# A change to a kernel

A Trainium2 kernel in raw Bass. Each change is traced through the code before it is run; then its result is given, and at the end why.

## The inputs

From the reference program:

~~~python
kernel_name = 'mk_xattn_ffn_d1_seqx_r4_8832a4'
~~~

The reference program's inputs, by name, type and shape:

~~~text
x: float32 [16, 128, 256]
ctx_1024: float32 [16, 128, 256]
L0_xattn_w_q: float32 [256, 256]
L0_xattn_b_q: float32 [256]
L0_xattn_w_k: float32 [256, 256]
L0_xattn_b_k: float32 [256]
L0_xattn_w_v: float32 [256, 256]
L0_xattn_b_v: float32 [256]
L0_xattn_w_o: float32 [256, 256]
L0_xattn_b_o: float32 [256]
L0_ffn_W_fc: float32 [1024, 256]
L0_ffn_W_proj: float32 [256, 1024]
~~~

## The kernel

This version passes the check below. Parts that the changes do not touch are left out, as marked.

~~~python
import concourse.bass as bass
import numpy as np
from concourse import mybir
from contextlib import ExitStack
def layout():
    batches, seq, model, heads, ffn = 16, 128, 256, 16, 1024
    return batches, seq, model, heads, model // heads, ffn
def spikes_of(y, steps, beta, threshold):
    beta, threshold = np.float32(beta), np.float32(threshold)
    mem, count = np.float32(0.0), 0
    for _ in range(steps):
        reset = np.float32(mem > threshold)
        mem = beta * mem + y - reset * threshold
        count += int(mem > threshold)
    return count
def spike_levels(steps, beta, threshold):
    levels = []
    for j in range(steps):
        below = int(np.float32(0.0).view(np.int32))
        above = int(np.float32(steps * threshold).view(np.int32))
        while above - below > 1:
            middle = (below + above) // 2
            if spikes_of(np.int32(middle).view(np.float32), steps, beta, threshold) > j:
                above = middle
            else:
                below = middle
        levels.append(float(np.int32(below).view(np.float32)))
    return levels
def xattn_ffn_program(nc, x, ctx_t, wq_t, wk_t, wv_t, wo_t, wfc_t, wproj_t, qk_bias, b_v, b_o, out):
    F32, F32R = mybir.dt.float32, mybir.dt.float32r
    BF16, F16, I32 = mybir.dt.bfloat16, mybir.dt.float16, mybir.dt.int32
    ALU = mybir.AluOpType
    ACT = mybir.ActivationFunctionType
    AX = mybir.AxisListType
    B, S, D, H, DH, F = layout()
    P = 128
    GB = 2
    G = B // GB
    GT = GB * S
    C = D // P
    FC = F // P
    FI = FC // 2
    HQ = 4
    NQ = H // HQ
    GQ = GB * NQ
    PARTS = 3
    KINDS = 2
    PART_ROWS = [[0, 0, 0, 1, 1, 2], [0, 1, 2, 0, 1, 0]]
    BLOCKS = len(PART_ROWS[0])
    ROWS = BLOCKS * DH
    ROWS_M = ROWS + PARTS
    QKB = 3
    VB = 3
    PB = 3
    HBUF = 4
    VW = PARTS * DH + 1
    HB = H // 2
    STEPS, BETA, THRESHOLD = 5, 0.9, 1.0
    LEVELS = spike_levels(STEPS, BETA, THRESHOLD)
    EPS = 1e-5
    WARM_UP, WARM = 56, 8
    SCALE = DH ** -0.5
    T_S1, T_MAX, T_MSPLIT, T_MT = -8, -7, -4, -3
    T_ST, T_PLO, T_PV, T_OEV, T_OT, T_OP = 0, 1, 2, 6, 7, 8
    T_NORM1, T_CTX, T_XT = -22, -17, -20
    T_QK = [-13, -14]
    T_V, T_XB = -10, 3
    T_DEV2, T_NORM2, T_XT2 = 13, 14, 16
    T_G = [18, 20, 22, 24]
    T_H = [21, 23, 25, 27]
    T_Y, T_LIF, T_FIN = 27, [29, 30, 31, 32, 33], 34
    LEAD_NORM, LEAD_XT, LEAD_V = [0, -5, -4], [0, -5, -4], [0, 2]
    LEAD_QK, LEAD_V_C = [[0, 0], [0, 1]], [-2, 2]
    T_STATS1, T_DEV1, T_WV, T_WO = [-17, -5, -1, 4, 12, 20, 28], [-15, -4, 0, 7, 15, 23, 31], -15, -2
    STATS1_LOAD = [1, 2, 2, 3, 3, 3, 3]
    T_FC, T_PROJ = 0, 1
    PLO_DVE = (0, 2)
    def plo_on_dve(i):
        return i % NQ in PLO_DVE
    FILL = T_G[0] - T_S1 - 2
    FILL_GROUPS, T_AHEAD = 4, -6
    QUARTERS = range(min(T_NORM1, T_CTX), (G - 1) * GQ + T_FIN + 1)
    def at(u, start, step, count):
        i, rest = divmod(u - start, step)
        return i if rest == 0 and 0 <= i < count else None
    def group_at(u, start):
        return at(u, start, GQ, G)
    def lead_at(u, start, lead):
        for g in range(G):
            if u == start + GQ * g - (lead[g] if g < len(lead) else 0):
                return g
        return None
    def batch_at(u, start):
        return at(u, start, NQ, B)
    def quarter_at(u, start):
        return at(u, start, 1, B * NQ)
    ctx = ExitStack()
    with ctx:
        def sb(name, shape, dt):
            return ctx.enter_context(nc.sbuf_tensor(name, shape, dt))
        def pb(name, shape, dt):
            return ctx.enter_context(nc.psum_tensor(name, shape, dt))
        def sem(name):
            return ctx.enter_context(nc.semaphore(name))
        X = sb("X", [P, B, D], F32)
        xn = sb("xn", [P, GB, D], F32)
        xn2 = sb("xn2", [P, GB, D], F32)
        xt_hi = sb("xt_hi", [P, C, GT], F32R)
        xt_lo = sb("xt_lo", [P, C, GT], F32R)
        ctx_raw = sb("ctx_raw", [P, C, GT], F32)
        ctx_hi = sb("ctx_hi", [P, C, GT], F32R)
        ctx_lo = sb("ctx_lo", [P, C, GT], F32R)
        qk_rest = sb("qk_rest", [P, KINDS, C, GT], F32)
        parts = sb("parts", [P, KINDS, PARTS, C, GT], BF16)
        H8 = H // C
        K_first = sb("K_first", [P, C, GT], F32)
        Q_first = sb("Q_first", [P, H8, C, GT], F32)
        Q = sb("Q", [P, QKB, H, GT], BF16)
        K = sb("K", [P, QKB, H, GT], BF16)
        V = sb("V", [P, VB, GB, H, VW], BF16)
        v_rest = sb("v_rest", [P, GB, D], F32)
        row_max = sb("row_max", [P, 3, H], F32)
        m_rest = sb("m_rest", [P, H], F32)
        m_parts = sb("m_parts", [P, PARTS, H], BF16)
        m_rows = sb("m_rows", [PARTS * H, 2, S], BF16)
        prob = sb("prob", [P, PB, HQ * S], F32)
        prob_hi, prob_lo = prob[:, :, :].bitcast(BF16)[:, :, 1::2], prob[:, :, :].bitcast(F16)[:, :, 0::2]
        inv_sum = sb("inv_sum", [P, H], F32)
        att = sb("att", [P, D], F32)
        att_hi = sb("att_hi", [P, C, S], F32R)
        att_lo = sb("att_lo", [P, C, S], F32R)
        x2_hi = sb("x2_hi", [P, C, GT], F32R)
        x2_lo = sb("x2_lo", [P, C, GT], F32R)
        h_act = sb("h_act", [P, HBUF, 2, GT], F32)
        y_in = sb("y_in", [P, GB, D], F32)
        spikes = sb("spikes", [P, GB, D], F32)
        w_sizes = [("k", C, D), ("q", C, D), ("v", C, D), ("o", C, D), ("fc", C, F), ("proj", FC, D)]
        q_space = Q[:, QKB - 1, :, :].rearrange("p h t -> p (h t)").bitcast(F32)
        W_raw = {n: q_space[:, C * D * i:C * D * (i + 1)].rearrange("p (c w) -> p c w", c=C)
                 for i, (n, c, w) in enumerate(w_sizes[0:4])}
        W_raw.update({n: sb(f"w_{n}_raw", [P, c, w], F32)[:, :, :] for n, c, w in w_sizes[4:]})
        W_hi = {n: sb(f"w_{n}_hi", [P, c, w], F32R) for n, c, w in w_sizes[0:5]}
        W_lo = {n: sb(f"w_{n}_lo", [P, c, w], F32R) for n, c, w in w_sizes[0:5]}
        WS = 512
        W_SLICES = C * F // WS
        bias_qk = sb("bias_qk", [P, 2 * C], F32)
        of_head = sb("of_head", [P, H8], F32)
        bias_v = sb("bias_v", [P, C], F32)
        bias_v_wide = sb("bias_v_wide", [P, C, P], F32)
        bias_o = sb("bias_o", [P, D], F32)
        ident = sb("ident", [P, P], F32)
        ident_bf = sb("ident_bf", [P, P], BF16)
        stats = sb("stats", [P, 2, B, 6], F32)
        mean_var = sb("mean_var", [P, 2, B, 2], F32)
        var_eps = sb("var_eps", [P, 2, B], F32)
        exponent = sb("exponent", [P, B], F32)
        rstd = sb("rstd", [P, 2, B], F32)
        shift = sb("shift", [P, 2, B], F32)
        p_s = pb("p_s", [P, HQ, S], F32)
        p_st = pb("p_st", [P, HQ * S], F32)
        p_o = pb("p_o", [P, 2, 512], F32)
        p_t = pb("p_t", [P, 512], F32)
        p_g = pb("p_g", [P, 2, GT], F32)
        p_y = pb("p_y", [P, GB, D], F32)
        p_mm = pb("p_mm", [P, 512], F32)
        p_heads = p_o[:, :, 0:HB * VW].rearrange("p b (h d) -> p b h d", h=HB)
        att_heads = att[:, :].rearrange("p (b h d) -> p b h d", b=2, h=HB)
        inv_heads = inv_sum[:, :].rearrange("p (b h) -> p b h", b=2)
        p_t_bf = p_t[:, :].bitcast(BF16)
        p_v = p_mm[:, :].rearrange("p (k h d) -> p k h d", k=GB, h=H)
        def p_qk(kind, g, m):
            if kind == 0 and g < FILL_GROUPS:
                return p_y[:, m, :]
            return p_mm[:, GT * m:GT * (m + 1)]
        def y_bank(g, k):
            return p_mm[:, 0:D] if g == G - 1 and k else p_y[:, k, :]
        def scores(i):
            if i < FILL and i % 2:
                return p_g[:, :, :].rearrange("p j (h s) -> p (j h) s", s=S)
            return p_s[:, :, :]
        def scores_read(i):
            return i if i > FILL else i - 1
        x_in = [sem(f"x_in_{i}") for i in range(4)]
        ctx_in, w_in = sem("ctx_in"), {n: sem(f"w_in_{n}") for n, _, _ in w_sizes}
        of_head_done, zero_done = sem("of_head_done"), sem("zero_done")
        q_first_raw, q_first_done, k_first_done = sem("q_first_raw"), sem("q_first_done"), sem("k_first_done")
        bias_qk_in, bias_v_in, bias_o_in = sem("bias_qk_in"), sem("bias_v_in"), sem("bias_o_in")
        bias_wide_done, bias_product, bias_o_done = sem("bias_wide_done"), sem("bias_product"), sem("bias_o_done")
        w_hi_done = {n: sem(f"w_hi_{n}") for n, _, _ in w_sizes[0:5]}
        w_lo_done = {n: sem(f"w_lo_{n}") for n, _, _ in w_sizes[0:5]}
        ident_step, ident_done = sem("ident_step"), sem("ident_done")
        k_ones_done, k_ones_copied, v_ones_done = sem("k_ones_done"), sem("k_ones_copied"), sem("v_ones_done")
        norm_step = sem("norm_step")
        exponent_done, rstd_step, aggr1_done, aggr2_done = (sem(n) for n in ("exponent_done", "rstd_step", "aggr1_done", "aggr2_done"))
        msplit_step = sem("msplit_step")
        dev1_done, dev2_done = sem("dev1_done"), sem("dev2_done")
        xn_done, xt_done, xt_hi_done, xt_lo_done = (sem(n) for n in ("xn_done", "xt_done", "xt_hi_done", "xt_lo_done"))
        ctx_hi_done, ctx_lo_done = sem("ctx_hi_done"), sem("ctx_lo_done")
        qk_done, qk_a, qk_r, qk_b, qk_c, stacked = (
            [sem(n + k) for k in ("_q", "_k")] for n in ("done", "part_a", "rest", "part_b", "part_c", "stacked"))
        v_done, v_a, v_r, v_b, v_c = (sem(n) for n in ("v_done", "v_a", "v_r", "v_b", "v_c"))
        s_done, max_done, msplit_done = sem("s_done"), sem("max_done"), sem("msplit_done")
        mt_done, mcopy_done, mrow_in = sem("mt_done"), sem("mcopy_done"), sem("mrow_in")
        st_done, exp_done, plo_done, plo_pool_done, pv_done = (
            sem(n) for n in ("st_done", "exp_done", "plo_done", "plo_pool_done", "pv_done"))
        inv_done = sem("inv_done")
        o_read, att_done, ot_done, ot_hi, ot_lo = (sem(n) for n in ("o_read", "att_done", "ot_done", "ot_hi", "ot_lo"))
        o_done, xb_done, x1_done, stats2_done = (sem(n) for n in ("o_done", "xb_done", "x1_done", "stats2_done"))
        xn2_done, xt2_done, xt2_hi, xt2_lo = (sem(n) for n in ("xn2_done", "xt2_done", "xt2_hi", "xt2_lo"))
        relu_done = sem("relu_done")
        g_done, sq_done, h_done = (sem(n) for n in ("g_done", "sq_done", "h_done"))
        y_done, count_done, fin_done = (sem(n) for n in ("y_done", "count_done", "fin_done"))
        out_done = sem("out_done")
        def w_slice(w, n, s):
            whole = w[n] if w is W_raw else w[n][:, :, :]
            return whole.rearrange("p c w -> p (c w)")[:, WS * s:WS * (s + 1)]
        block = ctx.enter_context(nc.Block())
        @block.sync
        def _(sp):
            def load_w(n, w):
                sp.dma_start(W_raw[n], w.rearrange("(c p) w -> p c w", p=P)).then_inc(w_in[n], 16)
            def load_x(b0, b1, done):
                sp.dma_start(X[:, b0:b1, :], x[b0:b1, :, :].rearrange("b s d -> s b d")).then_inc(done, 16)
            def load_ctx(g):
                if g:
                    sp.wait_ge(ctx_hi_done, g)
                    sp.wait_ge(ctx_lo_done, g)
                sp.dma_start(ctx_raw[:, :, :], ctx_t[:, GT * g:GT * (g + 1)].rearrange("(c p) t -> p c t", p=P))\
                    .then_inc(ctx_in, 16)
# ... lines 230 to 245 left out
            for u in QUARTERS:
                n = batch_at(u, T_MT)
                if n:
                    sp.wait_ge(mcopy_done, n + 1)
# ... lines 250 to 276 left out
                if u == T_PROJ:
                    load_w("proj", wproj_t)
                g = group_at(u, T_FIN)
                if g is not None:
                    if g < G - 1:
# ... lines 282 to 290 left out
        def _(pool):
            msplit_steps = [0]
            def msplit_tick(ins):
                msplit_steps[0] += 1
                ins.then_inc(msplit_step, 1)
                pool.wait_ge(msplit_step, msplit_steps[0])
            rstd_steps = [0]
            def rstd_tick(ins):
                rstd_steps[0] += 1
                ins.then_inc(rstd_step, 1)
                pool.wait_ge(rstd_step, rstd_steps[0])
            def deviation(k, b0, b1, done):
                v, y, t = (a[:, k, b0:b1] for a in (var_eps, rstd, shift))
                rstd_tick(nc.gpsimd.tensor_scalar(v, mean_var[:, k, b0:b1, 1], EPS, None, ALU.add))
                rstd_tick(nc.gpsimd.tensor_tensor(y, v, exponent[:, 0:b1 - b0], ALU.pow))
                rstd_tick(nc.gpsimd.tensor_tensor(t, mean_var[:, k, b0:b1, 0], y, ALU.mult))
                nc.gpsimd.tensor_scalar(t, t, -1.0, None, ALU.mult).then_inc(done, 1)
            def ones_of_k():
                pool.wait_ge(v_ones_done, 1)
                rows = K[ROWS:ROWS_M, 0, :, :].rearrange("p h t -> p (h t)").bitcast(F32)
                two_ones = float(np.array([0x3f803f80], np.uint32).view(np.float32)[0])
                nc.gpsimd.memset(rows, two_ones).then_inc(k_ones_done, 1)
                pool.wait_ge(k_ones_done, 1)
# ... lines 314 to 323 left out
            for u in QUARTERS:
                i = quarter_at(u, T_PLO)
                if i is not None and not plo_on_dve(i):
                    pool.wait_ge(exp_done, i + 1)
                    nc.gpsimd.tensor_tensor(prob_lo[:, i % PB, :], prob[:, i % PB, :], prob_hi[:, i % PB, :],
                                            ALU.subtract).then_inc(plo_pool_done, 1)
                n = batch_at(u, T_MSPLIT)
                if n is not None:
                    pool.wait_ge(max_done, NQ * (n + 1))
# ... lines 333 to 336 left out
                    msplit_tick(nc.gpsimd.tensor_scalar(m_parts[:, 0, :], m_rest[:, :], 1.0, None, ALU.mult))
                    msplit_tick(nc.gpsimd.tensor_tensor(m_rest[:, :], m_rest[:, :], m_parts[:, 0, :], ALU.subtract))
                    msplit_tick(nc.gpsimd.tensor_scalar(m_parts[:, 1, :], m_rest[:, :], 1.0, None, ALU.mult))
                    nc.gpsimd.tensor_tensor(m_parts[:, 2, :], m_rest[:, :], m_parts[:, 1, :],
                                            ALU.subtract).then_inc(msplit_done, 1)
                g = group_at(u, T_CTX + 1)
                if g is not None and g != 1:
# ... lines 344 to 346 left out
                    nc.gpsimd.tensor_tensor(ctx_lo[:, :, :], ctx_raw[:, :, :], ctx_hi[:, :, :].bitcast(F32),
                                            ALU.subtract).then_inc(ctx_lo_done, 1)
                g = lead_at(u, T_V + 3, LEAD_V_C)
                if g is not None:
# ... lines 351 to 354 left out
                    nc.gpsimd.tensor_tensor(V[:, g % VB, :, :, 2 * DH:3 * DH], rest,
                                            V[:, g % VB, :, :, DH:2 * DH], ALU.subtract).then_inc(v_c, 1)
                g = group_at(u, T_XB)
                if g is not None:
# ... lines 359 to 364 left out
                for kind in range(KINDS):
                    g = lead_at(u, T_QK[kind] + 2, LEAD_QK[kind])
                    if g:
                        pool.wait_ge(qk_b[kind], g)
                        nc.gpsimd.tensor_tensor(parts[:, kind, 2, :, :], qk_rest[:, kind, :, :],
                                                parts[:, kind, 1, :, :], ALU.subtract).then_inc(qk_c[kind], 1)
                for g in range(1, G):
                    if u == T_DEV1[g - 1]:
                        pool.wait_ge(aggr1_done, GB * (g + 1))
                        deviation(0, GB * g, GB * (g + 1), dev1_done)
                g = group_at(u, T_DEV2)
                if g is not None:
                    pool.wait_ge(aggr2_done, GB * (g + 1))
                    deviation(1, GB * g, GB * (g + 1), dev2_done)
        @block.scalar
        def _(act):
            def copy(dst, src):
                return nc.scalar.activation(dst, src, ACT.Copy)
            def split_hi(n, s):
                act.wait_ge(w_in[n], 16)
                copy(w_slice(W_hi, n, s), w_slice(W_raw, n, s)).then_inc(w_hi_done[n], 1)
            def normalise(dst, k, b, done):
                nc.scalar.activation(dst, X[:, b, :], ACT.Identity, bias=shift[:, k, b:b + 1],
                                     scale=rstd[:, k, b:b + 1]).then_inc(done, 1)
# ... lines 389 to 391 left out
            for u in QUARTERS:
# ... lines 393 to 398 left out
                for j in range(FI):
                    g = group_at(u, T_G[j] + 1)
                    if g is not None:
                        i = FI * g + j
                        act.wait_ge(relu_done, i + 1)
                        nc.scalar.activation(h_act[:, i % HBUF, :, :], h_act[:, i % HBUF, :, :],
                                             ACT.Square).then_inc(sq_done, 1)
                g = group_at(u, T_Y)
                if g is not None and g < G - 1:
                    act.wait_ge(h_done, FI * (g + 1))
# ... lines 409 to 417 left out
                if g is not None:
                    act.wait_ge(v_r, g + 1)
                    copy(V[:, g % VB, :, :, DH:2 * DH], v_rest[:, :, :].rearrange("p k (h d) -> p k h d", h=H))\
                        .then_inc(v_b, 1)
                n = batch_at(u, T_OT)
                if n is not None:
                    act.wait_ge(ot_done, n + 1)
                    if n:
                        act.wait_ge(o_done, n)
                    copy(att_hi[:, :, :], p_t[:, 0:D].rearrange("p (c s) -> p c s", c=C)).then_inc(ot_hi, 1)
                for j in range(FI):
                    g = group_at(u, T_G[j])
                    if g is not None:
                        i = FI * g + j
# ... lines 432 to 453 left out
                        for m in range(C):
                            nc.scalar.activation(parts[:, kind, 0, m, :], p_qk(kind, g, m), ACT.Identity,
                                                 bias=bias_qk[:, C * kind + m:C * kind + m + 1]).then_inc(qk_a[kind], 1)
                g = lead_at(u, T_V, LEAD_V)
                if g is not None:
                    act.wait_ge(v_done, g + 1)
                    if g >= VB:
                        act.wait_ge(pv_done, GQ * (g - VB + 1))
                    copy(V[:, g % VB, :, :, 0:DH], p_v).then_inc(v_a, 1)
                g = group_at(u, T_XT2)
                if g is not None:
                    act.wait_ge(xt2_done, g + 1)
                    if g:
                        act.wait_ge(g_done, FI * g)
                    copy(x2_hi[:, :, :], p_t[:, :].rearrange("p (c t) -> p c t", c=C)).then_inc(xt2_hi, 1)
                g = lead_at(u, T_XT, LEAD_XT)
                if g is not None:
                    act.wait_ge(xt_done, g + 1)
                    if g:
                        act.wait_ge(qk_done[0], g)
                    copy(xt_hi[:, :, :], p_t[:, :].rearrange("p (c t) -> p c t", c=C)).then_inc(xt_hi_done, 1)
                n = batch_at(u, T_MT)
                if n is not None:
                    act.wait_ge(mt_done, n + 1)
                    if n >= 2:
                        act.wait_ge(mrow_in, 16 * (n - 1))
                    copy(m_rows[:, n % 2, :], p_t_bf[0:PARTS * H, 0:S]).then_inc(mcopy_done, 1)
                    if n == 0:
                        act.wait_ge(mcopy_done, n + 1)
                        act.dma_start(Q[ROWS:ROWS_M, 0, :, S * n:S * (n + 1)], m_rows[:, n % 2, :]).then_inc(mrow_in, 16)
                g = lead_at(u, T_NORM1, LEAD_NORM)
                if g is not None:
                    act.wait_ge(dev1_done, g + 1)
                    if g:
                        act.wait_ge(xt_done, g)
                    for k in range(GB):
                        normalise(xn[:, k, :], 0, GB * g + k, xn_done)
                g = group_at(u, T_NORM2)
                if g is not None:
                    act.wait_ge(dev2_done, g + 1)
                    if g:
                        act.wait_ge(xt2_done, g)
                    for k in range(GB):
                        normalise(xn2[:, k, :], 1, GB * g + k, xn2_done)
                if u == T_WO:
                    split_hi("o", 0)
                if T_FC <= u < T_FC + W_SLICES:
                    split_hi("fc", u - T_FC)
                if u == T_NORM1:
                    split_hi("q", 0)
                if u == T_WV:
                    split_hi("v", 0)
        @block.vector
        def _(dve):
            norm_steps = [0]
            def norm_tick(ins):
                norm_steps[0] += 1
                ins.then_inc(norm_step, 1)
            def norm_settle():
                if norm_steps[0]:
                    dve.wait_ge(norm_step, norm_steps[0])
            def split_lo(n, s):
                dve.wait_ge(w_hi_done[n], s + 1)
                nc.vector.tensor_tensor(w_slice(W_lo, n, s), w_slice(W_raw, n, s),
                                        w_slice(W_hi, n, s).bitcast(F32), ALU.subtract).then_inc(w_lo_done[n], 1)
            def statistics(b0, b1):
                for b in range(b0, b1):
                    norm_tick(nc.vector.bn_stats(stats[:, 0, b, :], X[:, b, :]))
            def aggregate(b0, b1):
                norm_settle()
                for b in range(b0, b1):
                    nc.vector.bn_aggr(mean_var[:, 0, b, :], stats[:, 0, b, :]).then_inc(aggr1_done, 1)
            def count_spikes(u):
                for t in range(STEPS):
                    g = group_at(u, T_LIF[t])
                    if g is None or g == G - 1:
                        continue
                    if t:
                        dve.wait_ge(count_done, STEPS * g + t)
                        ins = nc.vector.scalar_tensor_tensor(out=spikes[:, :, :], in0=y_in[:, :, :], scalar=LEVELS[t],
                                                             in1=spikes[:, :, :], op0=ALU.is_gt, op1=ALU.add)
                    else:
                        dve.wait_ge(y_done, g + 1)
                        if g:
                            dve.wait_ge(fin_done, g)
                        ins = nc.vector.tensor_scalar(spikes[:, :, :], y_in[:, :, :], LEVELS[t], None, ALU.is_gt)
                    ins.then_inc(count_done, 1)
            def finish_batch(k):
                counted = STEPS * (G - 1 + k)
                ys, ss, xs = y_bank(G - 1, k), spikes[:, k, :], X[:, GB * (G - 1) + k, :]
                dve.wait_ge(h_done, FI * G + k)
                if k == 0:
                    dve.wait_ge(fin_done, G - 1)
                nc.vector.tensor_scalar(ss, ys, LEVELS[0], None, ALU.is_gt).then_inc(count_done, 1)
                for t in range(1, STEPS):
                    dve.wait_ge(count_done, counted + t)
                    nc.vector.scalar_tensor_tensor(out=ss, in0=ys, scalar=LEVELS[t], in1=ss,
                                                   op0=ALU.is_gt, op1=ALU.add).then_inc(count_done, 1)
                dve.wait_ge(count_done, counted + STEPS)
                nc.vector.scalar_tensor_tensor(out=xs, in0=ss, scalar=1.0 / STEPS, in1=xs, op0=ALU.mult,
                                               op1=ALU.add).then_inc(fin_done, 1)
            dve.wait_ge(ident_done, 1)
            nc.vector.tensor_copy(ident_bf[:, :], ident[:, :]).then_inc(ident_done, 1)
            nc.vector.memset(Q[0:ROWS, 0, :, :].rearrange("p h t -> p (h t)").bitcast(F32), 0.0).then_inc(zero_done, 1)
            nc.vector.memset(K[0:ROWS, 0, 0, 0:S], 0.0).then_inc(zero_done, 1)
            nc.vector.tensor_reduce(of_head[:, :], ident[:, :].rearrange("p (d h) -> p h d", h=H8),
                                    axis=AX.X, op=ALU.add).then_inc(of_head_done, 1)
            dve.wait_ge(x_in[0], 16)
            statistics(0, GB)
            aggregate(0, GB)
            split_lo("k", 0)
            split_lo("q", 0)
            for u in QUARTERS:
                if T_S1 - 1 <= u < T_S1 - 1 + NQ:
                    dve.wait_ge(of_head_done, 1)
                    dve.wait_ge(q_first_raw, C)
                    for h8 in range(HQ // C * (u - T_S1 + 1), HQ // C * (u - T_S1 + 2)):
                        nc.vector.tensor_scalar(Q_first[:, h8, :, :], qk_rest[:, 0, :, :], of_head[:, h8:h8 + 1], None,
                                                ALU.mult).then_inc(q_first_done, 1)
                n = batch_at(u, T_OEV)
                if n is not None:
                    dve.wait_ge(pv_done, NQ * (n + 1))
                    if n:
                        dve.wait_ge(ot_done, n)
                    nc.vector.reciprocal(inv_heads, p_heads[:, :, :, PARTS * DH]).then_inc(inv_done, 1)
                    nc.vector.tensor_reduce(att_heads, p_heads[:, :, :, 0:PARTS * DH].rearrange("p b h (a d) -> p b h d a", a=PARTS),
                                            AX.X, ALU.add).then_inc(o_read, 1)
                i = quarter_at(u, T_MAX)
                if i is not None:
                    n, q = divmod(i, NQ)
                    if q == 0 and n >= 3:
                        dve.wait_ge(msplit_done, n - 2)
                    dve.wait_ge(s_done, i + 1)
                    nc.vector.tensor_reduce(row_max[:, n % 3, HQ * q:HQ * (q + 1)], scores(i),
                                            AX.X, ALU.max).then_inc(max_done, 1)
                n = batch_at(u, T_OP + 1)
                if n is not None:
                    dve.wait_ge(o_done, n + 1)
                    dve.wait_ge(xb_done, n // GB + 1)
                    nc.vector.tensor_tensor(X[:, n, :], p_mm[:, 0:D], X[:, n, :], ALU.add).then_inc(x1_done, 1)
                n = batch_at(u, T_OT + 1)
                if n is not None:
                    dve.wait_ge(ot_hi, n + 1)
                    nc.vector.tensor_tensor(att_lo[:, :, :], p_t[:, 0:D].rearrange("p (c s) -> p c s", c=C),
                                            att_hi[:, :, :].bitcast(F32), ALU.subtract).then_inc(ot_lo, 1)
                g = lead_at(u, T_V + 1, LEAD_V)
                if g is not None:
                    if g:
                        dve.wait_ge(v_c, g)
                    dve.wait_ge(v_a, g + 1)
                    nc.vector.tensor_tensor(v_rest[:, :, :].rearrange("p k (h d) -> p k h d", h=H), p_v,
                                            V[:, g % VB, :, :, 0:DH], ALU.subtract).then_inc(v_r, 1)
                    if g == 0:
                        dve.wait_ge(ctx_hi_done, 2)
                        dve.wait_ge(v_done, 1)
                        nc.vector.tensor_tensor(ctx_lo[:, :, :], ctx_raw[:, :, :], ctx_hi[:, :, :].bitcast(F32),
                                                ALU.subtract).then_inc(ctx_lo_done, 1)
                if u == T_WO + 4:
                    dve.wait_ge(bias_o_in, 16)
                    dve.wait_ge(bias_product, 1)
                    nc.vector.tensor_tensor(bias_o[:, :], p_mm[:, 0:D], bias_o[:, :], ALU.add).then_inc(bias_o_done, 1)
                for kind in range(KINDS):
                    g = lead_at(u, T_QK[kind] + 1, LEAD_QK[kind])
                    if g:
                        if g > 1:
                            dve.wait_ge(qk_c[kind], g - 1)
                        if g == 1 and kind == 0:
                            dve.wait_ge(q_first_done, H8)
                        dve.wait_ge(qk_a[kind], C * g)
                        for m in range(C):
                            nc.vector.scalar_tensor_tensor(out=qk_rest[:, kind, m, :], in0=p_qk(kind, g, m),
                                                           scalar=bias_qk[:, C * kind + m:C * kind + m + 1],
                                                           in1=parts[:, kind, 0, m, :],
                                                           op0=ALU.add, op1=ALU.subtract).then_inc(qk_r[kind], 1)
                g = group_at(u, T_FIN)
                if g == G - 1:
                    for k in range(GB):
                        finish_batch(k)
                elif g is not None:
                    dve.wait_ge(count_done, STEPS * (g + 1))
                    xs = X[:, GB * g:GB * (g + 1), :]
                    nc.vector.scalar_tensor_tensor(out=xs, in0=spikes[:, :, :],
                                                   scalar=1.0 / STEPS, in1=xs, op0=ALU.mult,
                                                   op1=ALU.add).then_inc(fin_done, 1)
                g = lead_at(u, T_XT + 1, LEAD_XT)
                if g is not None:
                    dve.wait_ge(xt_hi_done, g + 1)
                    nc.vector.tensor_tensor(xt_lo[:, :, :], p_t[:, :].rearrange("p (c t) -> p c t", c=C),
                                            xt_hi[:, :, :].bitcast(F32), ALU.subtract).then_inc(xt_lo_done, 1)
                g = group_at(u, T_XT2 + 1)
                if g is not None:
                    dve.wait_ge(xt2_hi, g + 1)
                    nc.vector.tensor_tensor(x2_lo[:, :, :], p_t[:, :].rearrange("p (c t) -> p c t", c=C),
                                            x2_hi[:, :, :].bitcast(F32), ALU.subtract).then_inc(xt2_lo, 1)
                i = quarter_at(u, T_PLO)
                if i is not None and plo_on_dve(i):
                    dve.wait_ge(exp_done, i + 1)
                    nc.vector.tensor_tensor(prob_lo[:, i % PB, :], prob[:, i % PB, :], prob_hi[:, i % PB, :],
                                            ALU.subtract).then_inc(plo_done, 1)
                n = batch_at(u, T_OP + 1)
                if n is not None:
                    dve.wait_ge(x1_done, n + 1)
                    nc.vector.bn_stats(stats[:, 1, n, :], X[:, n, :]).then_inc(stats2_done, 1)
                    dve.wait_ge(stats2_done, n + 1)
                    nc.vector.bn_aggr(mean_var[:, 1, n, :], stats[:, 1, n, :]).then_inc(aggr2_done, 1)
                for g in range(1, G):
                    if u == T_STATS1[g - 1]:
                        dve.wait_ge(x_in[STATS1_LOAD[g - 1]], 16)
                        statistics(GB * g, GB * (g + 1))
                        aggregate(GB * g, GB * (g + 1))
                n = batch_at(u, T_OEV)
                if n is not None:
                    dve.wait_ge(inv_done, n + 1)
                    dve.wait_ge(o_read, n + 1)
                    nc.vector.tensor_tensor(att_heads, att_heads, inv_heads.unsqueeze(3).to_broadcast([P, 2, HB, DH]),
                                            ALU.mult).then_inc(att_done, 1)
                count_spikes(u)
                if u == T_WV:
                    split_lo("v", 0)
                if u == T_WO:
                    dve.wait_ge(bias_v_in, 16 * C)
                    nc.vector.tensor_copy(bias_v_wide[:, :, :],
                                          bias_v[:, :].unsqueeze(2).to_broadcast([P, C, P])).then_inc(bias_wide_done, 1)
                if u == T_WO + 1:
                    split_lo("o", 0)
                if T_FC + 1 <= u < T_FC + 1 + W_SLICES:
                    split_lo("fc", u - T_FC - 1)
        @block.tensor
        def _(pe):
            t_reader, mm_reader = [], []
            def free(reader):
                if reader:
                    pe.wait_ge(*reader)
            def product(dst, w, x, first, last):
                nc.tensor.matmul(dst, w[0], x[0], start=first, stop=False)
                nc.tensor.matmul(dst, w[0], x[1], start=False, stop=False)
                return nc.tensor.matmul(dst, w[1], x[0], start=False, stop=last)
            def transposed(src):
                for c in range(C):
                    for k in range(GB):
                        cols = slice(GT * c + S * k, GT * c + S * (k + 1))
                        last = nc.tensor.transpose(p_t[:, cols], src[:, k, P * c:P * (c + 1)], ident[:, :])
                return last
            pe.wait_ge(ident_done, 2)
            for _ in range(WARM_UP):
                nc.tensor.matmul(p_s[:, 0, :], ident_bf[:, :], ident_bf[:, :], start=True, stop=True)
            def warm(count):
                for _ in range(count):
                    nc.tensor.matmul(p_o[:, 0, HB * VW:512], ident_bf[:, :], ident_bf[:, 0:512 - HB * VW], start=True, stop=True)
            def scores_step(u):
                i = quarter_at(u, T_S1)
                if i is not None:
                    n, q = divmod(i, NQ)
                    g, k = divmod(n, GB)
                    toks = slice(S * k, S * (k + 1))
                    if i < NQ:
                        pe.wait_ge(k_first_done, C)
                        pe.wait_ge(q_first_done, HQ // C * (i + 1))
                    if g and q == 0 and k == 0:
                        for s in stacked:
                            pe.wait_ge(s, 16 * BLOCKS * g)
                    if i >= 2:
                        pe.wait_ge(max_done, scores_read(i))
                    for h in range(HQ):
                        h8, m = divmod(HQ * q + h, C)
                        if g == 0:
                            weights, moving = Q_first[:, h8, m, toks], K_first[:, m, toks]
                        else:
                            weights, moving = (a[0:ROWS, g % QKB, HQ * q + h, toks] for a in (Q, K))
                        last = nc.tensor.matmul(scores(i)[:, h, :], weights, moving, start=True, stop=True)
                    last.then_inc(s_done, 1)
            for u in QUARTERS:
                i = quarter_at(u, T_ST)
                if i is not None:
                    n, q = divmod(i, NQ)
                    g, k = divmod(n, GB)
                    if q == 0:
                        pe.wait_ge(mrow_in, 16 * (n + 1))
                        if i == 0:
                            pe.wait_ge(k_ones_done, 1)
                        if i == GQ:
                            pe.wait_ge(k_ones_copied, 16 * (QKB - 1))
                    if i:
                        pe.wait_ge(exp_done, i)
                    toks = slice(S * k, S * (k + 1))
                    if g == 0:
                        if i == 0:
                            pe.wait_ge(zero_done, 2)
                        nc.tensor.matmul(p_st[:, :], K[0:ROWS_M, g, 0, 0:S], Q[0:ROWS_M, g, HQ * q:HQ * (q + 1), toks],
                                         start=True, stop=False)
                        for h in range(HQ):
                            h8, m = divmod(HQ * q + h, C)
                            last = nc.tensor.matmul(p_st[:, S * h:S * (h + 1)], K_first[:, m, toks],
                                                    Q_first[:, h8, m, toks], start=False, stop=h == HQ - 1)
                    else:
                        for h in range(HQ):
                            last = nc.tensor.matmul(p_st[:, S * h:S * (h + 1)],
                                                    K[0:ROWS_M, g % QKB, HQ * q + h, toks],
                                                    Q[0:ROWS_M, g % QKB, HQ * q + h, toks],
                                                    start=True, stop=True)
                    last.then_inc(st_done, 1)
                if T_AHEAD <= u < T_G[0]:
                    scores_step(u)
                for i in range(FI):
                    g = group_at(u, T_G[i])
                    if g is not None:
                        if g == 0 and i == 0:
                            pe.wait_ge(w_lo_done["fc"], W_SLICES)
                            pe.wait_ge(max_done, FILL)
                        if i == 0:
                            pe.wait_ge(xt2_lo, g + 1)
                        if FI * g + i:
                            pe.wait_ge(relu_done, FI * g + i)
                        for j in range(2):
                            cols = slice(P * (2 * i + j), P * (2 * i + j + 1))
                            for c in range(C):
                                last = product(p_g[:, j, :], (W_hi["fc"][:, c, cols], W_lo["fc"][:, c, cols]),
                                               (x2_hi[:, c, :], x2_lo[:, c, :]), c == 0, c == C - 1)
                        last.then_inc(g_done, 1)
                for i in range(FI):
                    g = group_at(u, T_H[i])
                    if g is not None:
                        if g == 0 and i == 0:
                            pe.wait_ge(w_in["proj"], 16)
                            pe.wait_ge(qk_r[0], C * (FILL_GROUPS - 1))
                        if i == 0 and g:
                            pe.wait_ge(y_done, g)
                        pe.wait_ge(sq_done, FI * g + i + 1)
                        buf = (FI * g + i) % HBUF
                        def share(j, k):
                            return nc.tensor.matmul(y_bank(g, k), h_act[:, buf, j, S * k:S * (k + 1)],
                                                    W_raw["proj"][:, 2 * i + j, :],
                                                    start=2 * i + j == 0 and (k == 0 or g == G - 1),
                                                    stop=2 * i + j == FC - 1 and (k == GB - 1 or g == G - 1))
                        if FI * g + i == FI * G - 1:
                            for k in range(GB):
                                for j in range(2):
                                    last = share(j, k)
                                last.then_inc(h_done, 1)
                        else:
# ... lines 794 to 821 left out
                if g is not None:
# ... lines 823 to 831 left out
                    mm_reader = (v_r, g + 1)
                n = batch_at(u, T_OT)
                if n is not None:
                    pe.wait_ge(att_done, n + 1)
                    free(t_reader)
                    for c in range(C):
                        last = nc.tensor.transpose(p_t[:, S * c:S * (c + 1)], att[:, P * c:P * (c + 1)], ident[:, :])
                    last.then_inc(ot_done, 1)
                    t_reader = (ot_lo, n + 1)
                if u == T_WO + 3:
                    pe.wait_ge(w_in["o"], 16)
# ... lines 843 to 848 left out
                    mm_reader = (bias_o_done, 1)
                n = batch_at(u, T_OP)
                if n is not None:
                    if n == 0:
                        pe.wait_ge(w_lo_done["o"], 1)
                    pe.wait_ge(ot_lo, n + 1)
                    free(mm_reader)
                    for c in range(C):
                        last = product(p_mm[:, 0:D], (att_hi[:, c, :], att_lo[:, c, :]),
                                       (W_hi["o"][:, c, :], W_lo["o"][:, c, :]), c == 0, c == C - 1)
                    last.then_inc(o_done, 1)
                    mm_reader = (x1_done, n + 1)
                g = group_at(u, T_XT2)
                if g is not None:
                    pe.wait_ge(xn2_done, GB * (g + 1))
                    free(t_reader)
                    transposed(xn2).then_inc(xt2_done, 1)
                    t_reader = (xt2_lo, g + 1)
                g = quarter_at(u, T_S1)
                g = None if g is None else g // GQ
                if g and u < T_G[0] and not any(group_at(u, t) is not None for t in (*T_QK, T_V)):
                    warm(WARM)
                if not T_AHEAD <= u < T_G[0]:
                    scores_step(u)
                i = quarter_at(u, T_PV)
# ... lines 874 to 896 left out
                if g is not None:
# ... lines 898 to 902 left out
                    t_reader = (xt_lo_done, g + 1)
                n = batch_at(u, T_MT)
                if n is not None:
                    if n == 0:
# ... lines 907 to 912 left out
def kernel(**inputs):
    import concourse.bacc as bacc
    from concourse.bass_utils import run_bass_kernel_spmd
    B, S, D, H, DH, F = layout()
    C = D // 128
    a = {n: np.asarray(v) for n, v in inputs.items()}
    def by_dim(w):
        return w.reshape(H // C, C, DH, -1).transpose(1, 2, 0, 3).reshape(D, -1)
# ... lines 921 to 937 left out
    args = [nc.dram_tensor(n, v.shape, mybir.dt.from_np(v.dtype), kind="ExternalInput").ap()
            for n, v in arrays.items()]
    out = nc.dram_tensor("out", (B, S, D), mybir.dt.float32, kind="ExternalOutput").ap()
# ... lines 941 to 944 left out
~~~

## The check

Each version is built for the chip and then run in the instruction-level simulator with its race detector on. The run must end, and the outputs must be finite and agree with the reference within bounds. A version can fail by a data race, a semaphore race, a deadlock, NaN or inf, wrong values, a read of memory that it has not written, or a refusal by the build. The simulator fills memory that was never written with NaN and refuses most reads of bytes that still belong to an earlier tile. The race detector takes semaphore waits and drains, with what follows from them, as order. Queue order serves between TensorE's matmuls and transposes, except in the row-tile case below; on another engine it does not order a compute instruction's write after an earlier compute instruction's read, whatever the distance. It also counts as data races, when nothing orders them, two engines on one PSUM bank and 32-partition quadrant, reads included; two matmuls from different row tiles of one tiling mode into one bank and quadrant; and two Pool instructions in which different Q7 cores both read or both write the same 16 partitions, the cores being counted from each operand's start partition. A wait on an engine's compute instruction covers its earlier compute instructions. Most reads of SBUF or PSUM bytes last written under another tensor's name are refused, padding included.

## Change 1, to the kernel above

~~~diff
--- before.py
+++ after.py
@@ -65,10 +65,10 @@
     T_NORM1, T_CTX, T_XT = -22, -17, -20
     T_QK = [-13, -14]
     T_V, T_XB = -10, 3
-    T_DEV2, T_NORM2, T_XT2 = 13, 14, 16
-    T_G = [18, 20, 22, 24]
-    T_H = [21, 23, 25, 27]
-    T_Y, T_LIF, T_FIN = 27, [29, 30, 31, 32, 33], 34
+    T_DEV2, T_NORM2, T_XT2 = 13, 14, 15
+    T_G = [17, 19, 21, 23]
+    T_H = [20, 22, 24, 26]
+    T_Y, T_LIF, T_FIN = 26, [28, 29, 30, 31, 32], 33
     LEAD_NORM, LEAD_XT, LEAD_V = [0, -5, -4], [0, -5, -4], [0, 2]
     LEAD_QK, LEAD_V_C = [[0, 0], [0, 1]], [-2, 2]
     T_STATS1, T_DEV1, T_WV, T_WO = [-17, -5, -1, 4, 12, 20, 28], [-15, -4, 0, 7, 15, 23, 31], -15, -2
@@ -77,7 +77,7 @@
     PLO_DVE = (0, 2)
     def plo_on_dve(i):
         return i % NQ in PLO_DVE
-    FILL = T_G[0] - T_S1 - 2
+    FILL = (T_G[0] - T_S1) // 2 * 2 - 2
     FILL_GROUPS, T_AHEAD = 4, -6
     QUARTERS = range(min(T_NORM1, T_CTX), (G - 1) * GQ + T_FIN + 1)
     def at(u, start, step, count):
@@ -591,11 +591,6 @@
                     dve.wait_ge(o_done, n + 1)
                     dve.wait_ge(xb_done, n // GB + 1)
                     nc.vector.tensor_tensor(X[:, n, :], p_mm[:, 0:D], X[:, n, :], ALU.add).then_inc(x1_done, 1)
-                n = batch_at(u, T_OT + 1)
-                if n is not None:
-                    dve.wait_ge(ot_hi, n + 1)
-                    nc.vector.tensor_tensor(att_lo[:, :, :], p_t[:, 0:D].rearrange("p (c s) -> p c s", c=C),
-                                            att_hi[:, :, :].bitcast(F32), ALU.subtract).then_inc(ot_lo, 1)
                 g = lead_at(u, T_V + 1, LEAD_V)
                 if g is not None:
                     if g:
@@ -650,6 +645,11 @@
                     dve.wait_ge(exp_done, i + 1)
                     nc.vector.tensor_tensor(prob_lo[:, i % PB, :], prob[:, i % PB, :], prob_hi[:, i % PB, :],
                                             ALU.subtract).then_inc(plo_done, 1)
+                n = batch_at(u, T_OT)
+                if n is not None:
+                    dve.wait_ge(ot_hi, n + 1)
+                    nc.vector.tensor_tensor(att_lo[:, :, :], p_t[:, 0:D].rearrange("p (c s) -> p c s", c=C),
+                                            att_hi[:, :, :].bitcast(F32), ALU.subtract).then_inc(ot_lo, 1)
                 n = batch_at(u, T_OP + 1)
                 if n is not None:
                     dve.wait_ge(x1_done, n + 1)
~~~

### Trace

1. Hunks in order.
 - Constants: T_XT2 16→15; T_G, T_H, T_Y, T_LIF and T_FIN each one earlier. Touches p_t, p_g, p_y, h_act, x2_hi/x2_lo, y_in, spikes.
 - FILL becomes (T_G[0] - T_S1) // 2 * 2 - 2. Touches `scores`, `scores_read` and the wait on `max_done, FILL`.
 - DVE: the att_lo block leaves T_OT + 1.
 - DVE: the same block returns at T_OT, after the prob_lo block. Touches p_t, att_hi, att_lo, ot_hi, ot_lo.

2. FILL was 18+8-2 = 24 and is now 25//2*2-2 = 22. Odd i < 22 use p_g, so i=21 is the last there. i=20 and i=22 use p_s. Does each write wait for the last reader of its bank? i=21 waits max_done 20, which covers i=19. i=22 is not > 22, so it waits 21, covering i=20. i=23 waits 23, covering i=22. i=24 waits 24. An unrounded FILL of 23 would have let i=23 wait only 22; the rounding avoids that.

3. p_g handover: G 0 at u=17 waits `max_done, FILL` = 22, which includes i=21, read by DVE at u=14. After that no scores enter p_g, so no bank conflict there.

4. Can scores and max lock? At u=15 PE issues i=23 early and needs max 23. DVE does MAX i=22 at u=15, needing s_done 23 from PE at u=14. At u=16 i=24 needs MAX 23, in DVE's u=16. From u=17 `scores_step` runs late: i=25 waits max 25, while DVE at u=17 needs s_done 25 from PE's u=16. PE's G 0 in between needs xt2_lo 1 from DVE's u=16. All point backwards.

5. p_t: OT falls at 7+4n, XT2 now at 15+8g, so both share u=15 (n=2, g=0). PE transposes att, sets `t_reader = (ot_lo, n + 1)`, and XT2's `free(t_reader)` waits ot_lo 3. With att_lo left at T_OT+1, DVE's next MAX would come first; the move brings it to u=15.

6. Does DVE now block on ot_hi too early? At u=15 it first does MAX i=22 and V+1 for g=3 (v_a 4 from ACT's u=14, v_c 3 from Pool's u=9). prob_lo i=14 has i%4=2, so DVE does it next, after exp_done 15 from ACT's u=14. att_lo then needs ot_hi 3, from ACT's copy after ot_done 3. PE needs att_done 3 (DVE u=14) and ot_lo 2 or a later reader. ACT also needs o_done 2, PE u=12. At u=7+4n, printed DVE work after att_lo feeds nothing that PE needs before OT. Lines 794 to 831 (PE) and 409 to 417 (ACT) are left out.

7. att_lo overwrite: ot_hi comes after ACT's `act.wait_ge(o_done, n)`, so the previous product has read att_lo. ACT and DVE reads of the p_t bank are ordered by ot_hi. PE's next p_t write waits ot_lo, and `att_hi` is written before its DVE read.

8. x2 reuse at u=23, g=1: PE runs G 3 (relu_done 3, ACT u=21), then OT n=4, then XT2. ACT's copy waits xt2_done 2 and g_done 4, so x2_hi is free; x2_lo follows through xt2_hi at u=24. G 4 at u=25 waits xt2_lo 2. MT at u=25 waits the same reader, now a step earlier than before.

9. XT2's input: aggr2 for n=1 is at DVE u=13, DEV2 at 13, NORM2 at 14, PE at 15. No wait points ahead.

10. Feed-forward end: H at 20, 22, 24, 26, squares at 18, 20, 22, 24, T_Y at 26 after H 3. H 0 waits `qk_r[0]` 6, i.e. groups 1 to 3, DVE's last at u=12, so p_y is free. LIF ends at u=32 and FIN is at 33. Next T_Y is 34; its y_in wait is left out, but its distance to LIF is unchanged.

11. Last group: H at 76 puts y_bank(7,1) in p_mm. The last product there, n=15 at u=68, is read before x1_done 16, then aggr2, dev2, xn2_done 16, which PE waited on at XT2, u=71. QUARTERS ends at 89, where finish_batch runs.

12. Warm matmuls in p_o bank 0 now stop at u=16. Do they meet DVE's reads at u=6+4n? u=2, 6, 10, 14 are QK or V steps and are skipped, so the change adds no new pair.

13. No fault found. The riskiest access is XT2's write of p_t in the same quarter as OT, closed by `free(t_reader)` on ot_lo with att_lo now in that quarter. The left-out ACT and PE lines are the remaining risk. The forecast is a pass.

Verdict before the run: it passes the check (chance of passing: 88 in 100).

### Result

The version passed the check. It also gave the right result on a Trainium2 chip.

## Why change 1 passed

A near version failed with a data race:

~~~text
PsumBankConflict: PSUM bank conflict (core 0): PE WRITE(p_s) and the earlier DVE READ(p_s) both use PSUM bank 0, partitions 0-31, and nothing orders them: the earlier instruction is DVE instruction #114 and engine PE is only synchronized with DVE instructions through #112.
Prior Instruction I-1716 : DVE TensorReduce wait:S[s_done]>=23 out=[dt.float32@row_max_set+40:[[48, 128], [1, 4]]] in=[dt.float32@p_s_set:[[512, 128], [128, 4], [1, 128]]] op=AluOpType.max axis=AxisListType.X  update:S[max_done]++1
[cut]
~~~

From that version to this one:

~~~diff
--- before.py
+++ after.py
@@ -78,5 +78,5 @@
     def plo_on_dve(i):
         return i % NQ in PLO_DVE
-    FILL = T_G[0] - T_S1 - 2
+    FILL = (T_G[0] - T_S1) // 2 * 2 - 2
     FILL_GROUPS, T_AHEAD = 4, -6
     QUARTERS = range(min(T_NORM1, T_CTX), (G - 1) * GQ + T_FIN + 1)
@@ -592,9 +592,4 @@
                     dve.wait_ge(xb_done, n // GB + 1)
                     nc.vector.tensor_tensor(X[:, n, :], p_mm[:, 0:D], X[:, n, :], ALU.add).then_inc(x1_done, 1)
-                n = batch_at(u, T_OT + 1)
-                if n is not None:
-                    dve.wait_ge(ot_hi, n + 1)
-                    nc.vector.tensor_tensor(att_lo[:, :, :], p_t[:, 0:D].rearrange("p (c s) -> p c s", c=C),
-                                            att_hi[:, :, :].bitcast(F32), ALU.subtract).then_inc(ot_lo, 1)
                 g = lead_at(u, T_V + 1, LEAD_V)
                 if g is not None:
@@ -651,4 +646,9 @@
                     nc.vector.tensor_tensor(prob_lo[:, i % PB, :], prob[:, i % PB, :], prob_hi[:, i % PB, :],
                                             ALU.subtract).then_inc(plo_done, 1)
+                n = batch_at(u, T_OT)
+                if n is not None:
+                    dve.wait_ge(ot_hi, n + 1)
+                    nc.vector.tensor_tensor(att_lo[:, :, :], p_t[:, 0:D].rearrange("p (c s) -> p c s", c=C),
+                                            att_hi[:, :, :].bitcast(F32), ALU.subtract).then_inc(ot_lo, 1)
                 n = batch_at(u, T_OP + 1)
                 if n is not None:
~~~

The easiest place to break was the handover of scores between `p_g` and `p_s`. T_G[0] is now 17. The old formula gives FILL = 17 + 8 - 2 = 23, the new one 25 // 2 * 2 - 2 = 22.

The near version keeps `FILL = T_G[0] - T_S1 - 2`. There i = 22 and i = 23 both use `p_s`, yet `return i if i > FILL else i - 1` makes i = 23 wait for only 22 maxima, leaving the reduce of i = 22 unordered. The message fits: a DVE reduce of `p_s` with s_done>=23, which is i = 22, against a PE write of `p_s`, likely the scores of i = 23. The checker rule, in line with the skill's PSUM page, is that two engines on one bank and quadrant need an order. With 22, i = 23 waits for 23.

The other hunks move `att_lo`. At u = 23 the XT2 transposes wait for ot_lo 5 before the late `scores_step`. With the block at T_OT + 1, DVE's reduce of i = 31 would come first and need s_done 32 from that same step: a cycle (not run). At T_OT the reduce of i = 30 precedes it instead, and its scores come at u = 22.

The trace in hindsight. The forecast was right. Step 2 decided it: it counted FILL as 22, gave i = 23 a wait of 23, and named the failing value of 23 with its wait of 22, which is the near version's race.

Step 5 found the second risk, the shared quarter of OT and XT2, but worked only u = 15, where the scores of i = 23 are issued early, so even the old place would not lock there; the first cycle would be at u = 23. Step 6 checks DVE's new order at u = 15 and step 8 follows PE and ACT at u = 23; neither names DVE's reduce of i = 30 ahead of `att_lo` at u = 23.

The pass settles the doubts over left-out PE and ACT lines in step 6 and over the left-out y_in wait in step 10, for the simulator; the chip run gave the right result.

To carry over. When a schedule shift changes the parity of a bound that alternates two PSUM buffers, list the buffer and the wait for each index around the bound. When it puts two users of one bank in the same step, check that the release between them needs nothing issued after the second user.
